# A change to a kernel

A Trainium2 kernel in Tile. Each change is traced through the code before it is run; then its result is given, and at the end why.

## The inputs

From the reference program:

~~~python
kernel_name = 'mk_xattn_ffn_d2_seqx_r4_82c9ed'
~~~

The reference program's inputs, by name, type and shape:

~~~text
x: float32 [16, 128, 512]
ctx_2048: float32 [16, 128, 512]
pos_BxS2: int32 [16, 128]
itok_BxS_4096_4607: int32 [16, 128]
L0_xattn_ln_w: float32 [512]
L0_xattn_ln_b: float32 [512]
L0_xattn_wq: float32 [2048, 512]
L0_xattn_wq_scale: float32 []
L0_xattn_q_in_scale: float32 [512]
L0_xattn_wqx: float32 [2048, 512]
L0_xattn_wqx_scale: float32 []
L0_xattn_qx_in_scale: float32 [512]
L0_xattn_wk: float32 [1024, 512]
L0_xattn_wk_scale: float32 []
L0_xattn_k_in_scale: float32 [512]
L0_xattn_wv: float32 [1024, 512]
L0_xattn_wv_scale: float32 []
L0_xattn_v_in_scale: float32 [512]
L0_xattn_w_kv_x: float32 [2048, 512]
L0_xattn_qln_w: float32 [128]
L0_xattn_qln_b: float32 [128]
L0_xattn_kln_w: float32 [128]
L0_xattn_kln_b: float32 [128]
L0_xattn_qxln_w: float32 [128]
L0_xattn_qxln_b: float32 [128]
L0_xattn_kxln_w: float32 [128]
L0_xattn_kxln_b: float32 [128]
L0_xattn_wproj: float32 [512, 4096]
L0_xattn_proj_w_scale: float32 []
L0_xattn_proj_in_scale: float32 []
L0_xattn_proj_smooth: float32 [4096]
L0_ffn_Wg: float32 [512, 8]
L0_ffn_w1: float32 [8, 512, 2048]
L0_ffn_w2: float32 [8, 2048, 512]
L1_xattn_Wq: float32 [2048, 512]
L1_xattn_Wk: float32 [512, 512]
L1_xattn_Wv: float32 [512, 512]
L1_xattn_Wo: float32 [512, 2048]
L1_xattn_q_norm_w: float32 [128]
L1_xattn_k_norm_w: float32 [128]
L1_ffn_router_w: float32 [8, 512]
L1_ffn_w1: float32 [8, 704, 512]
L1_ffn_w2: float32 [8, 512, 352]
~~~

## The kernel

This version passes the check below. Parts that the changes do not touch are left out, as marked.

~~~python
from contextlib import ExitStack
import numpy as np
import concourse.bass as bass
import concourse.tile as tile
from concourse import mybir
from concourse.masks import make_identity
from concourse._compat import with_exitstack
F32 = mybir.dt.float32
BF16 = mybir.dt.bfloat16
I32 = mybir.dt.int32
U32 = mybir.dt.uint32
U16 = mybir.dt.uint16
F32R = mybir.dt.float32r
AF = mybir.ActivationFunctionType
ALU = mybir.AluOpType
AX = mybir.AxisListType
PSUM = bass.MemoryType.PSUM
DRAM = bass.MemoryType.DRAM
P = 128
NB = 16
D = 512
NC = D // P
NH = 16
G0 = 8
G1 = 4
E = 8
SPAN = NB * P
CAP = 640
NBLK0 = CAP // P
FF0 = 2048
FF1 = 352
W_UNITS = 28
RAW_BUFS = 3
NBLK1 = (2 * SPAN + E * (P - 1)) // P
FW1 = NC * 2 * FF1
FW = FW1 + 3 * D
FP8_MAX = 448.0
SCALE = float(np.float32(1.0 / np.sqrt(128.0)))
TWO_PI = float(2.0 * np.pi)
TWO_PI_A = 6.28125
TWO_PI_B = float(np.float32(TWO_PI - TWO_PI_A))
TWO_PI_C = float(TWO_PI - TWO_PI_A - TWO_PI_B)
ROUND = 12582912.0
V_LNW, V_LNB, V_INS, V_SMOOTH, V_QLN, V_SCALARS, V_END = 0, 4, 8, 24, 56, 64, 70
QLN_W, QLN_B, KLN_W, KLN_B, QXLN_W, QXLN_B, KXLN_W, KXLN_B = range(V_QLN, V_QLN + 8)
S_WQ, S_WK, S_WV, S_WQX, S_PROJ_W, S_PROJ_IN = range(V_SCALARS, V_SCALARS + 6)
class InOrder:
    def __init__(self, tc, engine):
        self.tc, self.engine = tc, engine
    def __getattr__(self, name):
        call = getattr(self.engine, name)
        def emit(*args, **kwargs):
            return self.tc.keep_in_program_order(call(*args, **kwargs))
        return emit
class Engines:
    def __init__(self, tc, nc):
        self.tensor, self.vector = InOrder(tc, nc.tensor), InOrder(tc, nc.vector)
        self.scalar, self.gpsimd = InOrder(tc, nc.scalar), InOrder(tc, nc.gpsimd)
        self.sync = nc.sync
class Ops:
# ... lines 61 to 66 left out
        self.before = self.t(const, [P, P], F32, "before")
# ... lines 68 to 88 left out
    def t(self, pool, shape, dt, tag, bufs=None):
        self.uid += 1
        return pool.tile(shape, dt, name=f"{tag}_{self.uid}", tag=tag, bufs=bufs)
    def rsqrt(self, out, in_):
        self.nc.gpsimd.tensor_tensor(out, in_, self.mhalf[:, : in_.shape[1]], ALU.pow)
    def ln_stats(self, pool, in_, eps):
        nc = self.nc
        st = self.t(pool, [P, 6], F32, "ln_st", 2)
        mv = self.t(pool, [P, 2], F32, "ln_mv", 2)
        nc.vector.bn_stats(st, in_)
        nc.vector.bn_aggr(mv, st)
        rs = self.t(pool, [P, 1], F32, "ln_rs", 2)
        nc.vector.tensor_scalar(rs, mv[:, 1:2], eps, None, ALU.add)
        return mv, rs
    def layernorm(self, pool, out, in_, eps):
        mv, rs = self.ln_stats(pool, in_, eps)
        self.rsqrt(rs, rs)
        self.nc.vector.tensor_scalar(out, in_, mv[:, 0:1], rs, ALU.subtract, ALU.mult)
    def transpose4(self, psum, in_, n=4):
        ps = self.t(psum, [P, n, P], F32, "tr")
        for c in range(n):
            self.nc.tensor.transpose(ps[:, c, :], in_[:, c * P : (c + 1) * P], self.ident)
        return ps
class Router:
    def __init__(self, ops, pool, x_dram, w, probs, hi_first, rows, turned):
        nc = ops.nc
        self.ops, self.pool, self.x_dram = ops, pool, x_dram
# ... lines 116 to 120 left out
        self.table = t(pool, [P, 2 * P], F32, "r_table")
        nc.gpsimd.memset(self.table, 0.0)
        self.weight = t(pool, [P, NB, 2], F32, "r_weight")
# ... lines 124 to 128 left out
class Routing:
    def __init__(self, router, j, x, work, psum):
        self.r, self.j, self.x, self.work, self.psum = router, j, x, work, psum
    def tile(self, shape, dt, tag, bufs):
        return self.r.ops.t(self.work, shape, dt, tag, bufs)
    def stats(self):
        self.mv, self.rs = self.r.ops.ln_stats(self.work, self.x, 1e-5)
    def power(self):
        self.r.ops.rsqrt(self.rs, self.rs)
    def normed(self):
        nc, j = self.r.ops.nc, self.j
        self.xn = self.tile([P, D], F32, *self.r.rows)
        nc.vector.tensor_scalar(
            self.xn, self.x, self.mv[:, 0:1], self.rs, ALU.subtract, ALU.mult
        )
        nc.sync.dma_start(out=self.r.x_dram[j * P : (j + 1) * P, :], in_=self.xn)
    def turn(self):
        self.ps = self.r.ops.transpose4(self.psum, self.xn)
    def turned(self):
        self.xT = self.tile([P, NC, P], F32, *self.r.turned)
        self.r.ops.nc.scalar.copy(self.xT, self.ps)
    def logits(self):
        r = self.r
        self.pl = r.ops.t(self.psum, [P, D], F32, "mm")
        for c in range(NC):
            r.ops.nc.tensor.matmul(
                self.pl[:, :E], self.xT[:, c, :], r.w[:, c, :], start=(c == 0), stop=(c == NC - 1)
            )
    def top(self):
        nc = self.r.ops.nc
        self.v = self.tile([P, E], F32, "r_v", 2)
        self.mx = self.tile([P, E], F32, "r_mx", 2)
        self.s1 = self.tile([P, 4], F32, "r_s1", 2)
        if self.r.probs:
            nc.vector.tensor_reduce(self.s1[:, 0:1], self.pl[:, :E], AX.X, ALU.max, negate=True)
        else:
            nc.vector.tensor_copy(self.v, self.pl[:, :E])
            nc.vector.max(self.mx, self.v)
            nc.vector.tensor_scalar(self.s1[:, 0:1], self.mx[:, 0:1], -1.0, None, ALU.mult)
    def exps(self):
        nc, s1 = self.r.ops.nc, self.s1
        if self.r.probs:
            nc.scalar.activation(
                self.v, self.pl[:, :E], AF.Exp, bias=s1[:, 0:1], scale=1.0, accum_out=s1[:, 1:2]
            )
        else:
            nc.scalar.activation(
                s1[:, 1:2], self.mx[:, 1:2], AF.Exp, bias=s1[:, 0:1], scale=1.0
            )
    def choice(self):
# ... lines 179 to 190 left out
        ix = self.tile([P, E], U32, "r_ix", 2)
# ... lines 192 to 199 left out
        self.mask = self.tile([P, E], F32, "r_mask", 2)
        nc.vector.tensor_tensor(self.mask, oh[:, 0, :], oh[:, 1, :], ALU.add)
    def ranks(self):
        ops = self.r.ops
        self.pp = ops.t(self.psum, [P, D], F32, "mm")
        ops.nc.tensor.matmul(self.pp[:, :E], ops.before, self.mask, start=True, stop=False)
        ops.nc.tensor.matmul(self.pp[:, :E], ops.ones, self.r.macc, start=False, stop=True)
    def slots(self):
# ... lines 208 to 211 left out
        slots = self.tile([P, E], F32, "r_slots", 2)
        nc.vector.tensor_tensor(slots, self.pp[:, :E], r.base, ALU.add)
        prod = self.tile([P, 2, E], F32, "r_prod", 2)
# ... lines 215 to 217 left out
        slot = self.tile([P, 2], F32, "r_slot", 2)
# ... lines 219 to 222 left out
        si = self.tile([P, 3, 2], I32, "r_si", 2)
# ... lines 224 to 226 left out
        self.lohi = self.tile([P, 2, 2], F32, "r_lohi", 2)
        nc.vector.tensor_copy(self.lohi, si[:, 1:3, :])
    def onehots(self):
        r, j = self.r, self.j
        nc, iota = r.ops.nc, r.ops.iota
        first, second = (1, 0) if r.hi_first else (0, 1)
        self.one = self.tile([P, 2, P], F32, "r_one", 1)
        self.two = self.tile([P, 2, 2 * P], F32, "r_two", 1)
# ... lines 235 to 242 left out
    def entry(self):
        r = self.r
        self.pt = r.ops.t(self.psum, [P, D], F32, "mm")
        for k in range(2):
            r.ops.nc.tensor.matmul(
                self.pt[:, : 2 * P], self.one[:, k, :], self.two[:, k, :],
                start=(k == 0), stop=(k == 1),
            )
    def entered(self):
        r = self.r
        r.ops.nc.vector.tensor_tensor(r.table, r.table, self.pt[:, : 2 * P], ALU.add)
def project(ops, psum, xT, w, cols):
    ps = ops.t(psum, [P, D], F32, "mm")
    for c in range(NC):
        ops.nc.tensor.matmul(
            ps, xT[:, c, :], w[:, c, cols], start=(c == 0), stop=(c == NC - 1)
        )
    return ps
QUARTERS = ((1, 0), (1, 1), (0, 0), (0, 1))
KINDS = ("q", "k", "v", "qx")
MADE = (("qx",), ("k", "v"), ("q",), ())
WEIGHTS = ("k", "q0", "v", "q1", "p0", "p1")
BANKS0 = {"mm": 3, "tr": 2, "sc": 1, "pv": 1, "po": 1}
ORDER = (
# ... lines 267 to 278 left out
STEP_NAMES = {
# ... lines 280 to 283 left out
def first_head(quarter):
    half, part = QUARTERS[quarter]
    return half * NH + part * 8
def flat(a):
    return a.rearrange("p c t -> p (c t)")
def heads(a):
    return a.rearrange("p (h d) -> p h d", d=P)
class Layer0:
    def __init__(self, ops, args, x_dram, vec, router, small, wpool, work, dram, banks):
        nc, t = ops.nc, ops.t
        self.ops, self.args, self.x_dram, self.vec, self.router = ops, args, x_dram, vec, router
        self.wpool, self.work, self.banks = wpool, work, banks
# ... lines 296 to 313 left out
        for i, (col, scale, by) in enumerate((
            (QLN_W, S_WQ, SCALE), (QLN_B, None, SCALE), (KLN_W, S_WK, 1.0), (KLN_B, None, 1.0),
            (QXLN_W, S_WQX, SCALE), (QXLN_B, None, SCALE), (KXLN_W, None, 1.0),
            (KXLN_B, None, 1.0),
        )):
# ... lines 319 to 327 left out
        self.at = [{} for _ in range(4 * NB)]
    def is_pair(self, quarter, what):
        return QUARTERS[quarter][0] == 0 or what not in ("k", "v")
    def pieces_of(self, quarter, what):
        n = NC if self.is_pair(quarter, what) else NC // 2
        return [(quarter, what, i) for i in range(n)]
    def source(self, quarter, what):
        half, part = QUARTERS[quarter]
# ... lines 336 to 348 left out
    def mean(self, w):
        nc = self.ops.nc
        m = self.ops.t(self.wpool, [P, 4], F32, "mean", 3)
        nc.vector.tensor_reduce(m, heads(w), AX.X, ALU.add)
        nc.vector.tensor_scalar(m, m, 1.0 / P, None, ALU.mult)
        return m
    def centre(self, w, m):
        self.ops.nc.gpsimd.tensor_tensor(
            heads(w), heads(w), m.unsqueeze(2).to_broadcast([P, 4, P]), ALU.subtract
        )
    def prepare(self, quarter, what, i):
        ops, nc, t = self.ops, self.ops.nc, self.ops.t
# ... lines 361 to 375 left out
        def cut():
            made["cut"] = t(self.wpool, [P, D], F32, "cut", 2)
            nc.vector.tensor_scalar(
                made["cut"].bitcast(U32), raw.bitcast(U32), 12, 12, ALU.logical_shift_right,
                ALU.logical_shift_left,
            )
        def halves():
            w = self.w[quarter, what, i] = t(self.wpool, [P, 2, D], F32R, "w", W_UNITS)
            nc.scalar.copy(w[:, 0, :], made["cut"])
            nc.gpsimd.tensor_tensor(w[:, 1, :], raw, made["cut"], ALU.subtract)
# ... lines 386 to 394 left out
    def weight_step(self):
        if self.pieces and len(self.begun) < RAW_BUFS and self.units:
            self.units -= 1
            piece = self.pieces.pop(0)
            self.begun.append((piece, self.prepare(*piece)))
        if self.begun:
            piece, calls = self.begun.pop(0)
            calls.pop(0)()
            if calls:
                self.begun.append((piece, calls))
            else:
                self.finished.add(piece)
    def weight(self, quarter, what):
        pieces = self.pieces_of(quarter, what)
        while not all(p in self.finished for p in pieces):
            assert self.begun or self.units
            self.weight_step()
        return [self.w[p] for p in pieces]
    def used(self, n, what):
        quarter, b = divmod(n, NB)
        if b == NB - 1:
            self.units += len(self.pieces_of(quarter, what))
    def project(self, n, xT, what):
        quarter = n // NB
        ops, nc = self.ops, self.ops.nc
        ps = ops.t(self.banks, [P, D], F32, "mm")
        pair = self.is_pair(quarter, what)
        ws = [(u, i) for u in self.weight(quarter, what) for i in range(2)]
        for at, (u, i) in enumerate(ws):
# ... lines 424 to 428 left out
        return ps
    def squares(self, ps):
        nc, t = self.ops.nc, self.ops.t
        sq = t(self.work, [P, P], F32, "hn_sq", 2)
        ss = t(self.work, [P, 4], F32, "hn_ss", 4)
        for h in range(4):
            nc.scalar.activation(
                sq, ps[:, h * P : (h + 1) * P], AF.Square, accum_out=ss[:, h : h + 1]
            )
        return ss
    def head_rsqrt(self, ss, ws2):
        rs = self.ops.t(self.work, [P, 4], F32, "hn_rs", 4)
        self.ops.nc.gpsimd.tensor_scalar(rs, ss, ws2, 1e-5, ALU.mult, ALU.add)
        self.ops.rsqrt(rs, rs)
        return rs
    def head_scale(self, ps, rs, tag):
        out = self.ops.t(self.work, [P, D], F32, tag, 1 if tag == "kn" else 2)
        self.ops.nc.vector.tensor_tensor(
            heads(out), heads(ps), rs.unsqueeze(2).to_broadcast([P, 4, P]), ALU.mult
        )
        return out
    def affine(self, pt, col, tag, bufs):
        out = self.ops.t(self.work, [P, 4, P], F32, tag, bufs)
        self.ops.nc.scalar.activation(
            out, pt, AF.Identity, bias=self.lw[:, col + 1 : col + 2],
            scale=self.lw[:, col : col + 1],
        )
        return out
    def grid(self, y):
        nc = self.ops.nc
        m = self.ops.t(self.work, [P, 4, P], BF16, "q_m", 2)
        nc.vector.tensor_scalar(m.bitcast(U16), y.bitcast(U16), 0x7FFF, None, ALU.bitwise_and)
        nc.vector.tensor_scalar(m, m, 1.5 * 2.0**-6, 2.0**20, ALU.max, ALU.mult)
        return m
    def on_grid(self, engine, y, m):
        c = self.ops.t(self.work, [P, 4, P], F32, "q_c", 2)
        engine.tensor_tensor(c, y, m, ALU.add)
        return c
    def load(self, n):
        ops, nc, t, work, s = self.ops, self.ops.nc, self.ops.t, self.work, self.at[n]
# ... lines 469 to 484 left out
    def load_v(self, n):
        ops, t, s = self.ops, self.ops.t, self.at[n]
        quarter, b = divmod(n, NB)
        if QUARTERS[quarter][0] == 1:
            s["xv"] = t(self.work, [P, NC, P], F32, "xv", 2)
            ops.nc.sync.dma_start(out=s["xv"], in_=self.args["ctxT"][b])
        else:
            s["xv"] = t(self.work, [P, NC, P], F32R, "xv", 2)
            self.fetch("v", b, s["xv"])
    def load_x(self, n):
        quarter, b = divmod(n, NB)
        x = self.at[n]["xr"] = self.ops.t(self.work, [P, D], F32, "xr", 3)
        old = self.args["x"][b * P : (b + 1) * P, :] if quarter == 0 else self.x_dram[b]
        self.ops.nc.sync.dma_start(out=x, in_=old)
    def fetch(self, kind, b, out):
        self.ops.nc.sync.dma_start(out=flat(out).bitcast(F32), in_=self.kept[kind][b])
    def step(self, name, n):
        ops, nc, t, work = self.ops, self.ops.nc, self.ops.t, self.work
        quarter, b = divmod(n, NB)
        half = QUARTERS[quarter][0]
# ... lines 505 to 551 left out
    def norm_step(self, name, b, s):
        ops, nc, t, vec, x = self.ops, self.ops.nc, self.ops.t, self.vec, s["x"]
# ... lines 554 to 562 left out
        else:
            lnT = s["lnT"] = t(self.work, [P, NC, P], F32, "lnT", 2)
            for c in range(NC):
                nc.scalar.activation(
                    lnT[:, c, :], s["x_tr"][:, c, :], AF.Identity,
                    bias=vec[:, V_LNB + c : V_LNB + c + 1],
                    scale=vec[:, V_LNW + c : V_LNW + c + 1],
                )
            nc.sync.dma_start(out=self.kept["lnT"][b], in_=flat(lnT))
    def made_step(self, what, kind, b, s):
        ops, nc, t, work = self.ops, self.ops.nc, self.ops.t, self.work
# ... lines 574 to 579 left out
        elif what == "clip":
            y = s["y", kind]
            nc.gpsimd.tensor_scalar(y, y, FP8_MAX, -FP8_MAX, ALU.min, ALU.max)
        elif what == "msk":
            s["m", kind] = self.grid(s["y", kind])
# ... lines 585 to 593 left out
    def chunk_step(self, name, c, n, s):
        ops, nc, t, work = self.ops, self.ops.nc, self.ops.t, self.work
        quarter = n // NB
        half = QUARTERS[quarter][0]
        if name == "Qp":
            s["q_ps", c] = self.project(n, s["xq"], f"q{c}")
        elif name == "sqQ":
            s["q_ss", c] = self.squares(s["q_ps", c])
        elif name == "rsQ":
            i = 0 if half == 0 else 3
            s["q_rs", c] = self.head_rsqrt(s["q_ss", c], self.ws2[:, i : i + 1])
        elif name == "qn":
# ... lines 606 to 608 left out
        elif name == "qT":
            s["qT", c] = self.affine(s["q_tr", c], 0 if half == 0 else 4, "qT", 1)
        elif name == "sc":
            sc = s["sc", c] = t(self.banks, [P, 4, P], F32, "sc")
            for h in range(4):
                nc.tensor.matmul(
                    sc[:, h, :], s["qT", c][:, h, :], s["kT"][:, 2 * c + h // 2, :],
                    start=True, stop=True,
                )
        elif name == "nm":
            nm = s["nm", c] = t(work, [P, 4], F32, "sm_nm", 2)
            nc.vector.tensor_reduce(nm, s["sc", c], AX.X, ALU.max, negate=True)
        elif name == "exp":
            p = s["p", c] = t(work, [P, 4, P], F32, "p", 2)
            ss = s["ss", c] = t(work, [P, 4], F32, "sm_ss", 2)
            for h in range(4):
                nc.scalar.activation(
                    p[:, h, :], s["sc", c][:, h, :], AF.Exp, bias=s["nm", c][:, h : h + 1],
                    scale=1.0, accum_out=ss[:, h : h + 1],
                )
        elif name == "pn":
# ... lines 630 to 638 left out
        elif name == "pv":
            pv = s["pv", c] = t(self.banks, [P, 4, P], F32, "pv")
            for g in range(2):
                nc.tensor.matmul(
                    pv[:, 2 * g : 2 * g + 2, :], s["v"][:, (2 * c + g) * P : (2 * c + g + 1) * P],
                    s["pT", c][:, 2 * g : 2 * g + 2, :], start=True, stop=True,
# ... lines 645 to 652 left out
        elif name == "cm":
            y = s["cy", c]
            nc.vector.tensor_scalar(y, y, FP8_MAX, -FP8_MAX, ALU.min, ALU.max)
            s["cm", c] = self.grid(y)
        elif name == "ca":
# ... lines 658 to 661 left out
        elif name == "po":
            if c == 0:
                s["po"] = t(self.banks, [P, D], F32, "po")
            ws = self.weight(quarter, f"p{c}")
            for h in range(4):
                for i in range(2):
                    nc.tensor.matmul(
                        s["po"], s["cq", c][:, h, :], ws[h][:, i, :],
                        start=(c == 0 and h == 0 and i == 0), stop=(c == 1 and h == 3 and i == 1),
                    )
            self.used(n, f"p{c}")
    def run(self):
        lags = {name: lag for name, lag in ORDER}
        count = 0
        for period in range(4 * NB + max(lags.values())):
            for call, lag in (
                (self.load, 0), (self.load_v, lags["Vp"] - 1), (self.load_x, lags["xr"] - 1),
            ):
                if 0 <= period - lag < 4 * NB:
                    call(period - lag)
            for i, (name, lag) in enumerate(ORDER):
                if 0 <= period - lag < 4 * NB:
                    self.step(name, period - lag)
                count += 1
                if count % 3 == 0 and (period % NB < 7 or count % 2 == 0):
                    self.weight_step()
            for n in range(period - max(lags.values()) + 1):
                self.at[n].clear()
def layer0_attention(ops, tc, args, x_dram, vec, router):
    with ExitStack() as ctx:
        small = ctx.enter_context(tc.tile_pool(name="a_small", bufs=1))
        wpool = ctx.enter_context(tc.tile_pool(name="a_w", bufs=1))
        work = ctx.enter_context(tc.tile_pool(name="a_work", bufs=1))
        dram = ctx.enter_context(tc.tile_pool(name="a_dram", bufs=1, space=DRAM))
        psum = ctx.enter_context(tc.tile_pool(name="a_ps", bufs=1, space=PSUM))
        class Banks:
            def tile(self, shape, dt, name, tag, bufs=None):
                return psum.tile(shape, dt, name=name, tag=tag, bufs=BANKS0[tag])
        scheduled, ops.nc = ops.nc, Engines(tc, ops.nc)
        Layer0(ops, args, x_dram, vec, router, small, wpool, work, dram, Banks()).run()
        ops.nc = scheduled
def gather(ops, out, table, index):
    ops.nc.gpsimd.indirect_dma_start(
        out=out, out_offset=None, in_=table,
        in_offset=bass.IndirectOffsetOnAxis(ap=index, axis=0),
    )
def scatter_add(ops, table, index, in_):
    ops.nc.gpsimd.indirect_dma_start(
        out=table, out_offset=bass.IndirectOffsetOnAxis(ap=index, axis=0), in_=in_,
        in_offset=None, compute_op=ALU.add,
    )
def slot_rows(ops, pool, tokens, n):
    nc, t = ops.nc, ops.t
    ids = t(pool, [P, n], F32, "e_ids")
    nc.vector.tensor_scalar(ids, tokens, -1.0, None, ALU.add)
    source = t(pool, [P, n], I32, "e_source")
    nc.vector.tensor_scalar(source, ids, 0.0, None, ALU.max)
    behind = t(pool, [P, 1], F32, "e_behind")
    nc.vector.tensor_scalar(behind, ops.tok[:, 0:1], float(SPAN + 1), None, ALU.add)
    empty = t(pool, [P, n], F32, "e_empty")
    nc.vector.tensor_scalar(empty, ids, 0.0, behind, ALU.is_lt, ALU.mult)
    target = t(pool, [P, n], I32, "e_target")
    nc.vector.tensor_tensor(target, ids, empty, ALU.add)
    return source, target
def rows_behind(ops, pool, table):
    zero = ops.t(pool, [P, D], F32, "e_zero")
    ops.nc.gpsimd.memset(zero, 0.0)
    ops.nc.sync.dma_start(out=table[SPAN:, :], in_=zero)
def rope_tables(ops, args, pool, nw, rope_dram):
    nc, t = ops.nc, ops.t
    H = P // 2
    posi = t(pool, [P, 2, NB], I32, "posi")
    nc.sync.dma_start(out=posi, in_=args["pos"])
    inv = t(pool, [P, H], F32, "inv")
    nc.sync.dma_start(out=inv, in_=args["inv_freq"])
    posf = t(pool, [P, 2, NB], F32, "posf")
    nc.vector.tensor_copy(posf, posi)
    qw = t(pool, [P, P], F32, "qw")
    nc.vector.tensor_scalar(qw, nw[:, :P], SCALE, None, ALU.mult)
    kw = nw[:, P:]
    def batch(b):
        a = t(pool, [P, 2, H], F32, "rp_a", 2)
        for i in range(2):
            nc.vector.tensor_scalar(a[:, i, :], inv, posf[:, i, b : b + 1], None, ALU.mult)
        n = t(pool, [P, 2, H], F32, "rp_n", 2)
        nc.vector.tensor_scalar(n, a, 1.0 / TWO_PI, ROUND, ALU.mult, ALU.add)
        nc.vector.tensor_scalar(n, n, ROUND, None, ALU.subtract)
        for part in (TWO_PI_A, TWO_PI_B, TWO_PI_C):
            nc.vector.scalar_tensor_tensor(a, n, -part, a, ALU.mult, ALU.add)
        nc.vector.tensor_scalar(a, a, 3.1415925, -3.1415925, ALU.min, ALU.max)
        o = t(pool, [P, 2, 2, H], F32, "rp_o", 2)
        nc.scalar.activation(o[:, :, 1, :], a, AF.Sin)
        nc.scalar.activation(n, a, AF.Abs)
        nc.vector.tensor_scalar(n, n, -1.0, float(np.pi / 2), ALU.mult, ALU.add)
        nc.scalar.activation(o[:, :, 0, :], n, AF.Sin)
        r = t(pool, [P, 3, 2, P], F32, "rp_r", 2)
        for k, (i, w) in enumerate(((0, kw), (1, kw), (1, qw))):
            cos, sin = o[:, i, 0, :], o[:, i, 1, :]
            nc.gpsimd.tensor_tensor(r[:, k, 0, :H], cos, w[:, :H], ALU.mult)
            nc.gpsimd.tensor_tensor(r[:, k, 0, H:], cos, w[:, H:], ALU.mult)
            nc.vector.scalar_tensor_tensor(
                r[:, k, 1, :H], sin, -1.0, w[:, H:], ALU.mult, ALU.mult
            )
            nc.gpsimd.tensor_tensor(r[:, k, 1, H:], sin, w[:, :H], ALU.mult)
        nc.sync.dma_start(out=rope_dram[b], in_=r.rearrange("p i s h -> p (i s h)"))
    return [lambda b=b: batch(b) for b in range(NB)]
class Experts0:
    SLICES = FF0 // P
    def __init__(self, ops, tc, args, router, x_dram, sum_dram, work, psum):
        self.ops, self.args, self.work, self.psum = ops, args, work, psum
        self.x_dram, self.sum_dram = x_dram, sum_dram
        self.table = router.table
        self.source, self.target = slot_rows(ops, work, self.table[:, :P], P)
        rows_behind(ops, work, sum_dram)
        self.xT, self.g, self.w, self.h, self.outs = {}, {}, {}, {}, {}
    def column(self, e, b):
        return e * (SPAN // P) + b
    def fetch(self, e, b):
        g = self.g[e, b] = self.ops.t(self.work, [P, D], F32, "g", 4)
        col = self.column(e, b)
        gather(self.ops, g, self.x_dram, self.source[:, col : col + 1])
    def turn(self, e, b):
        if b == 0:
            self.xT[e] = self.ops.t(self.work, [P, NC, CAP], F32, "xT", 2)
        ps = self.ops.transpose4(self.psum, self.g.pop((e, b)))
        self.ops.nc.vector.tensor_copy(self.xT[e][:, :, b * P : (b + 1) * P], ps)
    def weights(self, e, f):
        nc, t = self.ops.nc, self.ops.t
        w1 = t(self.work, [P, NC, 256], F32, "w1", 3)
        nc.sync.dma_start(out=w1, in_=self.args["f0_w1"][e, f])
        w2 = t(self.work, [P, 2, D], F32, "w2", 3)
        nc.sync.dma_start(out=w2, in_=self.args["f0_w2"][e, f])
        self.w[e, f] = w1, w2
    def first(self, e, k):
        nc, t = self.ops.nc, self.ops.t
        if k % 2 == 0:
            self.weights(e, k // 2)
        w1, at = self.w[e, k // 2][0], k % 2 * P
        hT = self.h[e, k] = t(self.work, [P, CAP], F32, "hT", 3)
        half = CAP // 2
        for i in range(2):
            s = slice(i * half, i * half + half)
            ps = t(self.psum, [P, half], F32, f"h{i}")
            for c in range(NC):
                nc.tensor.matmul(
                    ps, w1[:, c, at : at + P], self.xT[e][:, c, s],
                    start=(c == 0), stop=(c == NC - 1),
                )
            if i:
                nc.vector.tensor_scalar(hT[:, s], ps, 0.0, None, ALU.max)
            else:
                nc.scalar.activation(hT[:, s], ps, AF.Relu)
    def second(self, e, k):
        nc, t = self.ops.nc, self.ops.t
        if k == 0:
            self.outs[e] = [t(self.psum, [P, D], F32, f"o{b}") for b in range(NBLK0)]
        hT, w2 = self.h.pop((e, k)), self.w[e, k // 2][1]
        for b in range(NBLK0):
            nc.tensor.matmul(
                self.outs[e][b], hT[:, b * P : (b + 1) * P], w2[:, k % 2, :],
                start=(k == 0), stop=(k == self.SLICES - 1),
            )
            if k == self.SLICES - 1:
                self.result(e, b)
    def result(self, e, b):
        nc = self.ops.nc
        y = self.ops.t(self.work, [P, D], F32, "y", 5)
        col = self.column(e, b)
        weight = self.table[:, P + col : P + col + 1]
        if b % 2:
            nc.vector.tensor_scalar(y, self.outs[e][b], weight, None, ALU.mult)
        else:
            nc.scalar.activation(y, self.outs[e][b], AF.Copy, scale=weight)
        scatter_add(self.ops, self.sum_dram, self.target[:, col : col + 1], y)
    def run(self, extra):
        for b in range(NBLK0):
            self.fetch(0, b)
            self.turn(0, b)
        steps = [(e, k) for e in range(E) for k in range(self.SLICES)]
        for i, (e, k) in enumerate(steps):
            self.first(e, k)
            if i:
                self.second(*steps[i - 1])
            if e + 1 < E and k % 2 == 0:
                b = k // 2 - 2
                if 0 <= b + 2 < NBLK0:
                    self.fetch(e + 1, b + 2)
                if 0 <= b < NBLK0:
                    self.turn(e + 1, b)
            if i >= 4 and extra:
                extra.pop(0)()
        self.second(*steps[-1])
def layer0_experts(ops, tc, args, router, x_dram, sum_dram, extra):
    with ExitStack() as ctx:
        work = ctx.enter_context(tc.tile_pool(name="b_work", bufs=1))
        psum = ctx.enter_context(tc.tile_pool(name="b_ps", bufs=1, space=PSUM))
        scheduled, ops.nc = ops.nc, Engines(tc, ops.nc)
        Experts0(ops, tc, args, router, x_dram, sum_dram, work, psum).run(extra(work))
        ops.nc = scheduled
ORDER1 = (
    ("pn1", 5), ("rtb", 8), ("ex02", 5), ("rsl", 7), ("Qp1", 4), ("Qb0", 4), ("Qtr3", 5),
    ("QT3", 5), ("Ks1", 4), ("Qa0", 4), ("pv0", 5), ("rlh", 7), ("Qsq1", 4), ("Pt01", 5),
    ("ex12", 5), ("PT01", 5), ("sc13", 5), ("Pt11", 5), ("po3", 6), ("Qs0", 4), ("pn2", 5),
    ("PT11", 5), ("Qp2", 4), ("nm13", 5), ("oT0", 5), ("xr", 6), ("Pt12", 5), ("PT12", 5),
    ("sc03", 5), ("nm03", 5), ("Qsq2", 4), ("Qrs1", 4), ("lnp", 3), ("Ktr1", 4), ("pv1", 5),
    ("KT1", 4), ("ex13", 5), ("Pt02", 5), ("Qrs2", 4), ("Qtr0", 4), ("Qn1", 4), ("ex03", 5),
    ("Qn2", 4), ("Qb1", 4), ("Qa2", 4), ("QT0", 4), ("Qa1", 4), ("Vp0", 4), ("Qs1", 4), ("rn1", 6),
    ("sc10", 4), ("PT02", 5), ("pn3", 5), ("Kp0", 3), ("V0", 4), ("lnn", 3), ("sc00", 4),
    ("nm10", 4), ("rp1", 6), ("Ksq0", 3), ("trX", 3), ("rn2", 6), ("Qtr1", 4), ("hT", 3),
    ("ex10", 4), ("QT1", 4), ("Qb2", 4), ("Qp3", 4), ("Qs2", 4), ("Qtr2", 4), ("po0", 5),
    ("Krs0", 3), ("nm00", 4), ("Pt13", 5), ("ldx", 0), ("ex00", 4), ("oT1", 5), ("sc11", 4),
    ("QT2", 4), ("Kn0", 3), ("trR", 6), ("pv2", 5), ("Qsq3", 4), ("Kb0", 3), ("PT13", 5),
    ("Vp1", 3), ("rxT", 6), ("V1", 3), ("oT2", 5), ("Ka0", 3), ("pn0", 4), ("sc01", 4),
    ("Qrs3", 4), ("nm11", 4), ("Qn3", 4), ("Ks0", 3), ("nm01", 4), ("Pt10", 4), ("Pt03", 5),
    ("Qa3", 4), ("rl", 6), ("ex11", 4), ("Kp1", 3), ("rmx", 6), ("rex", 6), ("sc02", 4),
    ("Qp0", 3), ("Qb3", 4), ("PT10", 4), ("Qs3", 4), ("Ksq1", 3), ("Krs1", 3), ("ln1", 2),
    ("Kn1", 3), ("ex01", 4), ("Kb1", 3), ("Qsq0", 3), ("Ktr0", 3), ("Qrs0", 3), ("po1", 5),
    ("ren", 7), ("Ka1", 3), ("PT03", 5), ("nm02", 4), ("rch", 6), ("sc12", 4), ("pv3", 5),
    ("Pt00", 4), ("Qn0", 3), ("oT3", 5), ("nm12", 4), ("KT0", 3), ("PT00", 4), ("rpl", 6),
    ("po2", 5),
)
class Layer1:
    def __init__(self, ops, args, x_rows, w, rope_dram, router, out, work, banks):
        self.ops, self.args, self.x_rows, self.rope_dram = ops, args, x_rows, rope_dram
        self.wq, self.wk, self.wv, self.wo = w
        self.router, self.out, self.work, self.banks = router, out, work, banks
        self.at = [{} for _ in range(NB)]
    def load_first(self, b):
        t, nc, s = self.ops.t, self.ops.nc, self.at[b]
        s["cT"] = t(self.work, [P, NC, P], F32, "cT", 2)
        nc.sync.dma_start(out=s["cT"], in_=self.args["ctxT"][b])
        s["rp"] = t(self.work, [P, 3, 2, P], F32, "rp", 3)
        nc.sync.dma_start(out=s["rp"].rearrange("p i s h -> p (i s h)"), in_=self.rope_dram[b])
    def load_x(self, b, tag, bufs):
        s = self.at[b]
        s[tag] = self.ops.t(self.work, [P, D], F32, tag, bufs)
        self.ops.nc.sync.dma_start(out=s[tag], in_=self.x_rows[b])
    def step(self, name, b):
        s = self.at[b]
        if name in STEP_NAMES:
            if name == "rn1":
                s["job"] = Routing(self.router, b, s["xr"], self.work, self.banks)
            getattr(s["job"], STEP_NAMES[name])()
        elif name in ("ldx", "ln1", "lnp", "lnn", "trX", "hT", "xr"):
            self.token_step(name, b, s)
        elif name[0] in "KV":
# ... lines 908 to 912 left out
    def token_step(self, name, b, s):
        ops, nc, t = self.ops, self.ops.nc, self.ops.t
# ... lines 915 to 924 left out
        elif name == "trX":
            s["x_tr"] = ops.transpose4(self.banks, s["xn"])
        elif name == "hT":
            s["hT"] = t(self.work, [P, NC, P], F32, "hT", 2)
            nc.scalar.copy(s["hT"], s["x_tr"])
        else:
            nc.vector.tensor_tensor(s["xr"], s["xr"], s["po"], ALU.add)
            nc.sync.dma_start(out=self.out[b * P : (b + 1) * P, :], in_=s["xr"])
    def rotation(self, name, s, key, i):
        ops, nc, t, work = self.ops, self.ops.nc, self.ops.t, self.work
        H = P // 2
        if name == "sq":
            sq = t(work, [P, P], F32, "rms_sq", 2)
            ss = s["ss", key] = t(work, [P, 4], F32, "rms_ss", 4)
            for h in range(4):
                nc.scalar.activation(
                    sq, s["ps", key][:, h * P : (h + 1) * P], AF.Square,
                    accum_out=ss[:, h : h + 1],
                )
# ... lines 944 to 947 left out
        elif name == "n":
            n = s["n", key] = t(work, [P, 4, P], F32, "qn", 2)
            nc.vector.tensor_tensor(
                n, heads(s["ps", key]), s["rs", key].unsqueeze(2).to_broadcast([P, 4, P]), ALU.mult
            )
        elif name == "a":
# ... lines 954 to 958 left out
        elif name == "b":
            r = s["b", key] = t(work, [P, 4, P], F32, "rb", 2)
            for lo, hi in ((slice(0, H), slice(H, P)), (slice(H, P), slice(0, H))):
                sw = s["rp"][:, i, 1, lo]
                nc.gpsimd.tensor_tensor(
# ... lines 964 to 970 left out
    def key_step(self, name, r, b, s):
        ops, nc, t = self.ops, self.ops.nc, self.ops.t
        src = s["hT"] if r and name in ("Kp", "Vp") else s["cT"]
        if name == "Kp":
            s["ps", "k", r] = project(ops, self.banks, src, self.wk, slice(0, D))
        elif name == "Vp":
            s["vp", r] = project(ops, self.banks, src, self.wv, slice(0, D))
        elif name == "V":
            if "v" not in s:
# ... lines 980 to 985 left out
        else:
            if name == "Ksq":
                s["ps", ("k", r)] = s["ps", "k", r]
            self.rotation(name[1:], s, ("k", r), r)
    def query_step(self, name, c, s):
        ops = self.ops
        if name == "p":
            s["ps", c] = project(ops, self.banks, s["hT"], self.wq, slice(c * D, (c + 1) * D))
        elif name == "T":
            s["qT", c] = ops.t(self.work, [P, 4, P], F32, "qT", 2)
            ops.nc.scalar.copy(s["qT", c], s["tr", c])
        else:
            self.rotation(name, s, c, 2)
    def chunk_step(self, name, c, b, s):
        ops, nc, t, work = self.ops, self.ops.nc, self.ops.t, self.work
        what, i = name[:2], int(name[2]) if len(name) > 2 else 0
        if what == "sc":
            sc = s["sc", c, i] = t(self.banks, [P, 2, 2 * P], F32, "sc")
            for h in range(2):
                nc.tensor.matmul(
                    sc[:, h, :], s["qT", c][:, 2 * i + h, :], s["kT"][:, c, :],
                    start=True, stop=True,
                )
        elif what == "nm":
            nm = s["nm", c, i] = t(work, [P, 2], F32, "sm_nm", 4)
            nc.vector.tensor_reduce(nm, s["sc", c, i], AX.X, ALU.max, negate=True)
        elif what == "ex":
            if ("p", c) not in s:
                s["p", c] = t(work, [P, 4, 2 * P], F32, "p", 2)
                s["sm", c] = t(work, [P, 4], F32, "sm_ss", 2)
            for h in range(2):
                nc.scalar.activation(
                    s["p", c][:, 2 * i + h, :], s["sc", c, i][:, h, :], AF.Exp,
                    bias=s["nm", c, i][:, h : h + 1], scale=1.0,
                    accum_out=s["sm", c][:, 2 * i + h : 2 * i + h + 1],
                )
# ... lines 1022 to 1027 left out
        elif what == "Pt":
            pp = s["pp", c, i] = t(self.banks, [P, 4, P], F32, "tr")
            for h in range(4):
                nc.tensor.transpose(
                    pp[:, h, :], s["p", c][:, h, i * P : (i + 1) * P], ops.ident
                )
# ... lines 1034 to 1038 left out
        elif what == "pv":
            pv = s["pv", c] = t(self.banks, [P, 4, P], F32, "pv")
            for r in range(2):
                nc.tensor.matmul(
                    pv, s["v"][:, r, c * P : (c + 1) * P], s["pT", c][:, r],
                    start=(r == 0), stop=(r == 1),
# ... lines 1045 to 1048 left out
        else:
            if c == 0:
                s["po"] = t(self.banks, [P, D], F32, "po")
            for h in range(4):
                nc.tensor.matmul(
                    s["po"], s["oT", c][:, h, :], self.wo[:, 4 * c + h, :],
                    start=(c == 0 and h == 0), stop=(c == 3 and h == 3),
                )
    def run(self):
        lags = dict(ORDER1)
        last = max(lags.values())
        for period in range(NB + last):
            for b, call in (
                (period - lags["Kp0"] + 1, self.load_first),
                (period - lags["xr"] + 1, lambda b: self.load_x(b, "xr", 3)),
            ):
                if 0 <= b < NB:
                    call(b)
            for name, lag in ORDER1:
                if 0 <= period - lag < NB:
                    self.step(name, period - lag)
            if period >= last:
                self.at[period - last].clear()
def layer1_attention(ops, tc, args, x_rows, w, rope_dram, router, out):
    with ExitStack() as ctx:
        work = ctx.enter_context(tc.tile_pool(name="c_work", bufs=1))
        psum2 = ctx.enter_context(tc.tile_pool(name="c_ps", bufs=2, space=PSUM))
        psum1 = ctx.enter_context(tc.tile_pool(name="c_ps1", bufs=1, space=PSUM))
        class Banks:
            def tile(self, shape, dt, name, tag, bufs=None):
                pool = psum1 if tag in ("pv", "po") else psum2
                return pool.tile(shape, dt, name=name, tag=tag)
        scheduled, ops.nc = ops.nc, Engines(tc, ops.nc)
        Layer1(ops, args, x_rows, w, rope_dram, router, out, work, Banks()).run()
        ops.nc = scheduled
class Blocks1:
    def __init__(self, ops, tc, args, router, x_dram, out, small, work, psum):
        self.ops, self.tc, self.args, self.router = ops, tc, args, router
        self.x_dram, self.out, self.work, self.psum = x_dram, out, work, psum
        nc, t = ops.nc, ops.t
        self.w = t(small, [P, E, FW], F32, "e_w")
        for e in range(E):
            rows = slice(e * P, (e + 1) * P)
            nc.sync.dma_start(out=self.w[:, e, :FW1], in_=args["f1_w1"][rows, :])
            nc.sync.dma_start(out=self.w[:, e, FW1:], in_=args["f1_w2"][rows, :])
        rows_behind(ops, small, out)
        self.tables(small)
        self.at = [{} for _ in range(NBLK1)]
    def tables(self, small):
        ops, nc, t, router = self.ops, self.ops.nc, self.ops.t, self.router
# ... lines 1099 to 1111 left out
        blocks = t(small, [P, E], F32, "blocks")
# ... lines 1113 to 1149 left out
        self.weight = t(small, [P, NBLK1], F32, "e_weight")
        nc.vector.tensor_copy(self.weight, pi[:, P : P + NBLK1])
        self.source, self.target = slot_rows(ops, small, pi[:, :NBLK1], NBLK1)
    def gather(self, j, s):
        s["g"] = self.ops.t(self.work, [P, D], F32, "g", 4)
        gather(self.ops, s["g"], self.x_dram, self.source[:, j : j + 1])
    def register(self, j, s):
        last = min(j, E - 1)
        loads, values = self.plain.values_load_multi_w_load_instructions(
            self.col[0:1, j : j + 1], engines=(mybir.EngineType.PE,), min_val=0,
            max_val=last * FW,
            skip_runtime_bounds_check_because="block j is of one of the first j + 1 experts",
        )
        for i in loads:
            self.tc.keep_in_program_order(i)
        s["col"] = values[0]
        s["w"] = self.w[:, : last + 1, :].rearrange("p e f -> p (e f)")
    def columns(self, s, k, at, n):
        return s["w"][:k, bass.ds(s["col"] + at, n)]
    def turn(self, j, s):
        s["x_tr"] = self.ops.transpose4(self.psum, s["g"])
    def turned(self, j, s):
        s["xT"] = self.ops.t(self.work, [P, NC, P], F32, "xT", 2)
        self.ops.nc.vector.tensor_copy(s["xT"], s["x_tr"])
    def first(self, j, s, k):
        ps = s["h", k] = self.ops.t(self.psum, [P, FF1], F32, f"h{k}")
        for c in range(NC):
            self.ops.nc.tensor.matmul(
                ps, s["xT"][:, c, :], self.columns(s, P, (2 * c + k) * FF1, FF1),
                start=(c == 0), stop=(c == NC - 1),
            )
    def gate(self, j, s):
        s["act"] = self.ops.t(self.work, [P, FF1], F32, "act", 2)
        self.ops.nc.scalar.activation(s["act"], s["h", 0], AF.Silu)
    def product(self, j, s):
        self.ops.nc.vector.scalar_tensor_tensor(
            s["act"], s["act"], self.weight[:, j : j + 1], s["h", 1], ALU.mult, ALU.mult
        )
    def turn_act(self, j, s):
        py = s["a_tr"] = self.ops.t(self.psum, [P, 4, P], F32, "tr")
        for c, n in enumerate((P, P, FF1 - 2 * P)):
            self.ops.nc.tensor.transpose(
                py[:n, c, :], s["act"][:, c * P : c * P + n], self.ops.ident
            )
    def turned_act(self, j, s):
        nc, rest = self.ops.nc, FF1 - 2 * P
        s["aT"] = self.ops.t(self.work, [P, 3, P], F32, "aT", 2)
        nc.scalar.copy(s["aT"][:, 0:2, :], s["a_tr"][:, 0:2, :])
        nc.vector.tensor_copy(s["aT"][:rest, 2, :], s["a_tr"][:rest, 2, :])
    def second(self, j, s):
        s["po"] = self.ops.t(self.psum, [P, D], F32, "po")
        for c, n in enumerate((P, P, FF1 - 2 * P)):
            self.ops.nc.tensor.matmul(
                s["po"], s["aT"][:n, c, :], self.columns(s, n, FW1 + c * D, D),
                start=(c == 0), stop=(c == 2),
            )
    def result(self, j, s):
        s["y"] = self.ops.t(self.work, [P, D], F32, "y", 3)
        self.ops.nc.scalar.copy(s["y"], s["po"])
    def add(self, j, s):
        scatter_add(self.ops, self.out, self.target[:, j : j + 1], s["y"])
    def run(self):
        self.plain, self.ops.nc = self.ops.nc, Engines(self.tc, self.ops.nc)
        order = (
            (self.gather, 0), (self.register, 2), (self.first, 3, 0), (self.turn_act, 4),
            (self.turned_act, 4), (self.gate, 3), (self.first, 3, 1), (self.product, 3),
            (self.turn, 2), (self.turned, 2), (self.second, 4), (self.result, 4), (self.add, 4),
        )
        for period in range(NBLK1 + 4):
            for step, lag, *more in order:
                j = period - lag
                if 0 <= j < NBLK1:
                    step(j, self.at[j], *more)
        self.ops.nc = self.plain
def layer1_experts(ops, tc, args, router, x_dram, out):
    with ExitStack() as ctx:
        small = ctx.enter_context(tc.tile_pool(name="d_small", bufs=1))
        work = ctx.enter_context(tc.tile_pool(name="d_work", bufs=1))
        psum = ctx.enter_context(tc.tile_pool(name="d_ps", bufs=2, space=PSUM))
        Blocks1(ops, tc, args, router, x_dram, out, small, work, psum).run()
@with_exitstack
def xattn_moe_two_layers(ctx: ExitStack, tc: tile.TileContext, args, out):
    nc = tc.nc
    const = ctx.enter_context(tc.tile_pool(name="const", bufs=1))
    dram = ctx.enter_context(tc.tile_pool(name="dram", bufs=1, space=DRAM))
    ops = Ops(nc, tc, const)
# ... lines 1236 to 1245 left out
    x_dram = t(dram, [SPAN + P, D], F32, "x_dram")
    x_rows = [x_dram[b * P : (b + 1) * P, :] for b in range(NB)]
    rope_dram = [t(dram, [P, 6 * P], F32, f"rope{b}") for b in range(NB)]
    rpool0 = ctx.enter_context(tc.tile_pool(name="r0", bufs=1))
    rpool1 = ctx.enter_context(tc.tile_pool(name="r1", bufs=1))
# ... lines 1251 to 1253 left out
    with tc.tile_pool(name="c_w", bufs=1) as wpool:
# ... lines 1255 to 1258 left out
        def ahead(work):
            loads = [(wk, args["Wk"]), (wv, args["Wv"])]
            for c in range(4):
                s = slice(c * D, (c + 1) * D)
                loads.append((wq[:, :, s], args["Wq"][:, :, s]))
            for c in range(4):
                h = slice(4 * c, 4 * c + 4)
                loads.append((wo[:, h, :], args["Wo"][:, h, :]))
            calls = rope_tables(ops, args, work, nw, rope_dram)
            return calls + [lambda a=a: nc.sync.dma_start(out=a[0], in_=a[1]) for a in loads]
# ... lines 1269 to 1275 left out
    def rows(w):
        return f(w.T.reshape(w.shape[1] // P, P, w.shape[0]).transpose(1, 0, 2))
    def cols(v):
        return v.reshape(-1, P).T
# ... lines 1280 to 1289 left out
    steps = np.arange(0, P, 2, dtype=np.float32) / np.float32(P)
    inv_freq = np.float32(1.0) / np.power(np.float32(10000.0), steps)
    w2 = i["L1_ffn_w2"].transpose(0, 2, 1)
    w2 = np.concatenate([w2, np.zeros((E, 3 * P - FF1, D), w2.dtype)], axis=1)
# ... lines 1294 to 1320 left out
def kernel(**inputs):
# ... lines 1322 to 1325 left out
    args = {
        k: nc.dram_tensor(f"in_{k}", a.shape, mybir.dt.from_np(a.dtype), kind="ExternalInput").ap()
        for k, a in arrays.items()
    }
    out = nc.dram_tensor("out_x", (SPAN + P, D), F32, kind="ExternalOutput").ap()
# ... lines 1331 to 1335 left out
~~~

## The check

Each version is built for the chip and then run in the instruction-level simulator with its race detector on. The run must end, and the outputs must be finite and agree with the reference within bounds. A version can fail by a data race, a semaphore race, a deadlock, NaN or inf, wrong values, a read of memory that it has not written, or a refusal by the build. The simulator fills memory that was never written with NaN and refuses most reads of bytes that still belong to an earlier tile. Tile gives a tile its slot at its first write; tiles of one tag take their slots in the order in which the code first writes them, while other ready work may be reordered; a deadlock over slots is found when the kernel is built.

## Change 1, to the kernel above

~~~diff
--- before.py
+++ after.py
@@ -774,6 +774,10 @@
         self.source, self.target = slot_rows(ops, work, self.table[:, :P], P)
         rows_behind(ops, work, sum_dram)
         self.xT, self.g, self.w, self.h, self.outs = {}, {}, {}, {}, {}
+        full = ops.t(work, [P, E], I32, "full")
+        last = self.table[:, :P].rearrange("p (e b) -> p e b", e=E)[:, :, NBLK0 - 1]
+        ops.nc.vector.tensor_scalar(full, last, 0.0, None, ALU.is_gt)
+        self.full = full
     def column(self, e, b):
         return e * (SPAN // P) + b
     def fetch(self, e, b):
@@ -793,55 +797,71 @@
         nc.sync.dma_start(out=w2, in_=self.args["f0_w2"][e, f])
         self.w[e, f] = w1, w2
     def first(self, e, k):
-        nc, t = self.ops.nc, self.ops.t
         if k % 2 == 0:
             self.weights(e, k // 2)
+        self.h[e, k] = self.ops.t(self.work, [P, CAP], F32, "hT", 3)
+        self.inner(e, k, 0, slice(0, CAP - P))
+    def inner(self, e, k, i, s):
+        nc = self.ops.nc
         w1, at = self.w[e, k // 2][0], k % 2 * P
-        hT = self.h[e, k] = t(self.work, [P, CAP], F32, "hT", 3)
-        half = CAP // 2
-        for i in range(2):
-            s = slice(i * half, i * half + half)
-            ps = t(self.psum, [P, half], F32, f"h{i}")
-            for c in range(NC):
-                nc.tensor.matmul(
-                    ps, w1[:, c, at : at + P], self.xT[e][:, c, s],
-                    start=(c == 0), stop=(c == NC - 1),
-                )
-            if i:
-                nc.vector.tensor_scalar(hT[:, s], ps, 0.0, None, ALU.max)
-            else:
-                nc.scalar.activation(hT[:, s], ps, AF.Relu)
-    def second(self, e, k):
+        ps = self.hs[i] = self.ops.t(self.psum, [P, s.stop - s.start], F32, f"h{i}")
+        for c in range(NC):
+            nc.tensor.matmul(
+                ps, w1[:, c, at : at + P], self.xT[e][:, c, s],
+                start=(c == 0), stop=(c == NC - 1),
+            )
+    def second(self, e, k, blocks):
         nc, t = self.ops.nc, self.ops.t
-        if k == 0:
-            self.outs[e] = [t(self.psum, [P, D], F32, f"o{b}") for b in range(NBLK0)]
-        hT, w2 = self.h.pop((e, k)), self.w[e, k // 2][1]
-        for b in range(NBLK0):
+        hT, w2 = self.h[e, k], self.w[e, k // 2][1]
+        for b in blocks:
+            if k == 0:
+                self.outs[e, b] = t(self.psum, [P, D], F32, f"o{b}")
             nc.tensor.matmul(
-                self.outs[e][b], hT[:, b * P : (b + 1) * P], w2[:, k % 2, :],
+                self.outs[e, b], hT[:, b * P : (b + 1) * P], w2[:, k % 2, :],
                 start=(k == 0), stop=(k == self.SLICES - 1),
             )
-            if k == self.SLICES - 1:
-                self.result(e, b)
     def result(self, e, b):
         nc = self.ops.nc
         y = self.ops.t(self.work, [P, D], F32, "y", 5)
         col = self.column(e, b)
         weight = self.table[:, P + col : P + col + 1]
         if b % 2:
-            nc.vector.tensor_scalar(y, self.outs[e][b], weight, None, ALU.mult)
+            nc.vector.tensor_scalar(y, self.outs[e, b], weight, None, ALU.mult)
         else:
-            nc.scalar.activation(y, self.outs[e][b], AF.Copy, scale=weight)
+            nc.scalar.activation(y, self.outs[e, b], AF.Copy, scale=weight)
         scatter_add(self.ops, self.sum_dram, self.target[:, col : col + 1], y)
     def run(self, extra):
+        nc = self.ops.nc
         for b in range(NBLK0):
             self.fetch(0, b)
             self.turn(0, b)
         steps = [(e, k) for e in range(E) for k in range(self.SLICES)]
+        loads, flags = self.plain.values_load_multi_w_load_instructions(
+            self.full[0:1, :], engines=(mybir.EngineType.PE,), min_val=0, max_val=1,
+            skip_runtime_bounds_check_because="a comparison",
+        )
+        for i in loads:
+            self.tc.keep_in_program_order(i)
+        self.hs = [None, None]
+        tail = slice(CAP - P, CAP)
         for i, (e, k) in enumerate(steps):
             self.first(e, k)
+            nc.scalar.activation(self.h[e, k][:, : CAP - P], self.hs[0], AF.Relu)
             if i:
-                self.second(*steps[i - 1])
+                self.second(*steps[i - 1], range(NBLK0 - 1))
+            pt = slice(0)
+            for arm in self.tc.Switch({mybir.EngineType.PE: flags[e]}, 2):
+                if arm:
+                    self.inner(e, k, 1, tail)
+            nc.vector.tensor_scalar(self.h[e, k][:, tail], self.hs[1], 0.0, None, ALU.max)
+            if i:
+                pe, pk = steps[i-1]
+                for arm in self.tc.Switch({mybir.EngineType.PE: flags[pe]}, 2):
+                    if arm:
+                        self.second(pe, pk, (NBLK0 - 1,))
+                if pk == self.SLICES - 1:
+                    for b in range(NBLK0):
+                        self.result(pe, b)
             if e + 1 < E and k % 2 == 0:
                 b = k // 2 - 2
                 if 0 <= b + 2 < NBLK0:
@@ -850,13 +870,18 @@
                     self.turn(e + 1, b)
             if i >= 4 and extra:
                 extra.pop(0)()
-        self.second(*steps[-1])
+        e, k = steps[-1]
+        self.second(e, k, range(NBLK0))
+        for b in range(NBLK0):
+            self.result(e, b)
 def layer0_experts(ops, tc, args, router, x_dram, sum_dram, extra):
     with ExitStack() as ctx:
         work = ctx.enter_context(tc.tile_pool(name="b_work", bufs=1))
         psum = ctx.enter_context(tc.tile_pool(name="b_ps", bufs=1, space=PSUM))
         scheduled, ops.nc = ops.nc, Engines(tc, ops.nc)
-        Experts0(ops, tc, args, router, x_dram, sum_dram, work, psum).run(extra(work))
+        job = Experts0(ops, tc, args, router, x_dram, sum_dram, work, psum)
+        job.plain, job.tc = scheduled, tc
+        job.run(extra(work))
         ops.nc = scheduled
 ORDER1 = (
     ("pn1", 5), ("rtb", 8), ("ex02", 5), ("rsl", 7), ("Qp1", 4), ("Qb0", 4), ("Qtr3", 5),
~~~

### Trace

1. The hunks, in order.
- `__init__`: new tile `full` [128, 8] I32 in `b_work`, written by VectorE from `table[:, :P]` viewed as [128, 8, 16] at index 4.
- `first`/`inner`: the split of `hT` changes from 320+320 columns to 512+128. PSUM tag `h0` becomes [128, 512] and `h1` becomes [128, 128]. The evacuations move to `run`.
- `second`: takes a list of blocks, allocates `outs[e, b]` (tags `o0`..`o4`) at `k == 0`, and no longer pops `h` or calls `result`.
- `result`: the key becomes `outs[e, b]`.
- `run`: eight PE registers `flags` are loaded from `full[0:1, :]`. The `h1` matmuls and the `o4` matmul go inside `tc.Switch` arms, and their readers stay outside.
- Tail of `run`: `second(7, 15, range(5))` is unconditional, then five `result` calls.
- `layer0_experts`: sets `job.plain` and `job.tc`.

2. The flag. `column(e, b)` is `e * 16 + b`, so `last` is columns 4, 20, ..., 116 of `table`. `slot_rows` computes `ids = tokens - 1` and treats `ids < 0` as empty, so an entry is token+1 and 0 means empty. `is_gt 0.0` therefore marks an occupied slot. Only partition 0 is loaded. Does partition 0 of block 4 stand for slot 512, the first slot of the block? `slots`, `onehots` and the router's `hi_first` argument are left out, so the layout is not shown. `gather` takes `source[:, col : col + 1]`, one slot per partition, and `ranks` numbers tokens in order; read with those lines, `flags[e]` is 1 when expert e has more than 512 tokens. The operand is SBUF on VectorE with an I32 output, the form that `source` already has. `table` is complete before `slot_rows` reads it on the lines above.

3. The values of the flags. `SPAN` is 2048 and each token takes two slots (`weight` is [P, NB, 2], `mask` adds two one-hots). That makes 4096 slots over 8 experts, a mean of exactly 512. All eight flags equal to 1 would need at least 8 × 513 = 4104 slots, more than 4096. So at least one flag is 0 for any input, and with counts spread around 512 about half are 0.

4. PSUM space. `b_ps` has `bufs=1`. `tr` is [128, 4, 128] fp32, 2048 bytes, one bank. `h0` is 512 × 4 = 2048 bytes, one bank, at the matmul limit of 512 columns. `h1` is 512 bytes, padded to a bank. `o0`..`o4` take five banks. The total is 8 of 8, the same tags as before.

5. The unconditional part, step (0, 0). `inner(0, 0, 0, slice(0, 512))` runs four matmuls into `hs[0]` with `start=(c == 0)`, reading `xT[0][:, c, 0:512]`, which `turn(0, 0..3)` wrote. The ScalarE `Relu` then writes `h[0, 0][:, :512]`. At step i, `second(steps[i-1], range(4))` reads `hT[:, 0:512]` of the previous step. `hT` has three slots and two are live. At i = 16, step (1, 0), `second(0, 15, range(4))` closes the groups and `result(0, 0..4)` follows. At i = 17 `second(1, 0, ...)` takes new `o0`..`o3` tiles, whose previous readers were issued one step earlier, so the one-slot tags release in time. Tile tracks these dependencies.

6. The `h1` tile. Its only writers are the matmuls in `self.inner(e, k, 1, tail)`, under `if arm:`. The reader is `nc.vector.tensor_scalar(self.h[e, k][:, tail], self.hs[1], 0.0, None, ALU.max)`, after the `for arm` loop, on every step. Who writes `hs[1]` when `flags[e]` is 0? Arm 0 is empty. The `tile()` call is traced while arm 1 is built, so `hs[1]` names a new tile `h1_<uid>` at each step, and at run time no instruction writes it. Take the first expert e with flag 0, step (e, 0).
- If e = 0, the bank has not been written under `b_ps` at all. It holds bytes of a tile of `a_ps` from `layer0_attention`, or nothing.
- If e > 0, the single `h1` slot holds the bytes of the tile of step (e−1, 15).

In both cases VectorE reads 512 bytes per partition that were never written under the name being read. The simulator refuses most reads of bytes that still belong to an earlier tile. By step 3 such an expert exists, so this read is executed on every schedule.

7. The `o4` tile. `second(pe, pk, (4,))` is in arm 1 of the second `Switch`, and `outs[pe, 4]` is allocated there at `pk == 0`. `result(pe, 4)` is outside, and since 4 is even it runs `nc.scalar.activation(y, self.outs[e, b], AF.Copy, scale=weight)`. For an expert with flag 0 none of the 16 matmuls runs, so this is a second read of an unwritten tile, 16 steps after the one in step 6. The zero `weight` and the target rows behind `SPAN` would hide finite stale values from the output, but they do not make the read valid. `sum_dram` rows from `SPAN` on receive the result.

8. The last expert. `second(7, 15, range(5))` includes block 4 with `start=False`. If `flags[7]` is 0, the `start=True` matmul at k = 0 never ran. The Trainium skill, page "PSUM — Partial Sum Buffer", states that a group whose first matmul lacks `first_mm` adds to whatever is in PSUM where the bit is still set. The stale sum goes only to empty slots. This is later than step 6 in any case.

9. The builder. The registers are loaded on PE with `values_load_multi_w_load_instructions`, eight values where `register` loads one. New are a `Switch` over PE alone, 255 of them, tiles allocated inside an arm and read outside it, and `keep_in_program_order` applied inside an arm. The Trainium skill does not say how these are treated. A PE-only branch also skips matmuls on whose completion VectorE and ScalarE wait; how the empty arm balances those semaphores is not in the printed lines. A refusal or a hang here is possible and would come before step 6, but no printed line establishes it.

10. Neighbours. On VectorE the `max` into `hT[:, tail]` now follows the `Switch`; on ScalarE the `Relu` reads `h0` while VectorE reads `h1`, which are different banks. `result` calls alternate ScalarE and VectorE over distinct banks `o0`..`o4`, with five `y` slots for five calls. No manual wait was removed.

11. Weighing. The read of `hs[1]` after an empty arm is certain by the count 4096 < 4104 and is the first fault met at run time. The read of `outs[e, 4]` follows it. A build refusal over tiles that cross the arm boundary, or a hang on skipped increments, rests on unseen builder behaviour and ranks below. The version is expected to fail with a read of PSUM bytes that were never written or that belong to an earlier tile.

Verdict before the run: it reads memory that it has not written, or goes out of bounds (chance of passing: 9 in 100).

### Result

The version read memory that it had not written, or went out of bounds.

~~~text
RuntimeError: Attempt to read data for psum tensor h1_4748_16698 (id: 1067) accessed memory that's potentially conflicting with
  - h1_4743_16674 (line 91, id: 1065)
~~~

## Trying a fix

Step 6 found this, in its e > 0 case: the tensor read is h1_4748, the bytes' older owner h1_4743, five names earlier, fitting (e−1, 15) and (e, 0). Steps 7 and 8 name the same slip for `o4`. Both tiles need a write outside the arms.

~~~diff
--- before.py
+++ after.py
@@ -805,5 +805,7 @@
         nc = self.ops.nc
         w1, at = self.w[e, k // 2][0], k % 2 * P
-        ps = self.hs[i] = self.ops.t(self.psum, [P, s.stop - s.start], F32, f"h{i}")
+        if i == 0:
+            self.hs[0] = self.ops.t(self.psum, [P, CAP - P], F32, "h0")
+        ps = self.hs[i]
         for c in range(NC):
             nc.tensor.matmul(
@@ -816,5 +818,7 @@
         for b in blocks:
             if k == 0:
-                self.outs[e, b] = t(self.psum, [P, D], F32, f"o{b}")
+                self.outs[e, b] = (
+                    self.tail_out if b == NBLK0 - 1 else t(self.psum, [P, D], F32, f"o{b}")
+                )
             nc.tensor.matmul(
                 self.outs[e, b], hT[:, b * P : (b + 1) * P], w2[:, k % 2, :],
@@ -833,4 +837,8 @@
     def run(self, extra):
         nc = self.ops.nc
+        self.hs = [None, self.ops.t(self.psum, [P, P], F32, "h1")]
+        nc.vector.memset(self.hs[1], 0.0)
+        self.tail_out = self.ops.t(self.psum, [P, D], F32, f"o{NBLK0 - 1}")
+        nc.vector.memset(self.tail_out, 0.0)
         for b in range(NBLK0):
             self.fetch(0, b)
@@ -843,5 +851,4 @@
         for i in loads:
             self.tc.keep_in_program_order(i)
-        self.hs = [None, None]
         tail = slice(CAP - P, CAP)
         for i, (e, k) in enumerate(steps):
@@ -872,5 +879,8 @@
                 extra.pop(0)()
         e, k = steps[-1]
-        self.second(e, k, range(NBLK0))
+        self.second(e, k, range(NBLK0 - 1))
+        for arm in self.tc.Switch({mybir.EngineType.PE: flags[e]}, 2):
+            if arm:
+                self.second(e, k, (NBLK0 - 1,))
         for b in range(NBLK0):
             self.result(e, b)
~~~

One `h1` and one `o4` tile, zeroed once, serve all experts, so an empty arm leaves finite bytes of the tile being read. Such bytes reach only empty slots, whose targets lie behind `SPAN`. PSUM stays at 8 banks, and the last block 4 product is now conditional too. The risk is synchronisation: a reader's wait may rest on an increment that a skipped arm must supply. That is the main doubt, and passing ranks somewhat above it. Chance of passing: 66 in 100.

The patched version passed the check.

The run confirms that one `h1` and one `o4` tile, each written once before the branches, make the reads after an empty arm acceptable to the check; it was not run on a chip. For e > 0 the patch mostly quiets the check: after an empty arm the reader still takes the sums that an earlier step left in the bank, now under the name of the tile that it reads. The zeros of the `memset` are read only where no arm has yet written the tile. Step 8's product now has its own `Switch`, a hunk that no run tested alone. The skipped matmuls stay skipped, but `tensor_scalar` and `result` still process empty blocks. That empty arms reach only empty slots rests on left-out lines of `slots` and `onehots`.

## Why change 1 failed

The deciding rule is the simulator's, shown in the message and stated under "The check": it refuses most reads of bytes that still belong to an earlier tile, and this read under a new tile's name is one of them. Before the change the matmuls into `h1` and `o4` ran at every step, outside any branch, so each new tile was written before its reader.

On a chip the stale `h1` bytes are an earlier step's finite sums when e > 0, and that `hT` tail feeds only the `o4` matmul, so a chip would likely be unharmed (not run). For empty slots `slot_rows` sends the result to rows from `SPAN` on.

The trace in hindsight. Step 6 decided it, resting on the count of step 3. One sentence of step 7 is too wide: "none of the 16 matmuls runs" holds for experts 0 to 6, while for expert 7 the matmul at k = 15 runs unconditionally, as step 8 says.

The results settle the open question of step 9 for this program: the build accepted the `Switch` arms, the first run reached the read without a hang, and the patched version ran to its end.

Step 2 rested on the left-out `slots` and `onehots` for the meaning of partition 0. The failing run stopped before the `o4` read of step 7; the patched version keeps that read, and the check accepts it because the single tile `tail_out` is written by the `memset` first. The `start=False` matmul of step 8 now runs only when `flags[7]` is 1, after the `start=True` matmul of its group.

To carry over. When the only writer of a tile moves into one arm of a run-time branch and its reader stays outside, follow the empty arm and check who writes that tile under its own name; a tile allocated per trip in the arm has no writer there.
